# A change to a kernel

A Trainium2 kernel in Tile. Each change is traced through the code before it is run; then its result is given, and at the end why.

## The inputs

From the reference program:

~~~python
kernel_name = 'mk_xattn_seq_d4_seqx_r4_43d468'
~~~

The reference program's inputs, by name, type and shape:

~~~text
x: float32 [32, 112, 256]
ctx_1024: float32 [32, 375, 256]
L0_xattn_wq: float32 [1024, 256]
L0_xattn_wk: float32 [256, 256]
L0_xattn_wv: float32 [256, 256]
L0_xattn_wo: float32 [256, 1024]
L0_xattn_gq: float32 [256]
L0_xattn_gkv: float32 [256]
L1_xattn_ln1_g: float32 [256]
L1_xattn_ln1_b: float32 [256]
L1_xattn_ln2_g: float32 [256]
L1_xattn_ln2_b: float32 [256]
L1_xattn_ln3_g: float32 [256]
L1_xattn_ln3_b: float32 [256]
L1_xattn_a1_wq: float32 [256, 256]
L1_xattn_a1_wk: float32 [256, 256]
L1_xattn_a1_wv: float32 [256, 256]
L1_xattn_a1_wo: float32 [256, 256]
L1_xattn_a1_bo: float32 [256]
L1_xattn_a2_wq: float32 [256, 256]
L1_xattn_a2_wk: float32 [256, 256]
L1_xattn_a2_wv: float32 [256, 256]
L1_xattn_a2_wo: float32 [256, 256]
L1_xattn_a2_bo: float32 [256]
L1_xattn_ff_w1: float32 [256, 2048]
L1_xattn_ff_b1: float32 [2048]
L1_xattn_ff_w2: float32 [1024, 256]
L1_xattn_ff_b2: float32 [256]
L1_xattn_d_q1: float32 [1]
L1_xattn_d_k1: float32 [1]
L1_xattn_d_v1: float32 [1]
L1_xattn_d_w1: float32 [1]
L1_xattn_d_q2: float32 [1]
L1_xattn_d_k2: float32 [1]
L1_xattn_d_v2: float32 [1]
L1_xattn_d_w2: float32 [1]
L2_xattn_ln1_w: float32 [256]
L2_xattn_ln1_b: float32 [256]
L2_xattn_ln2_w: float32 [256]
L2_xattn_ln2_b: float32 [256]
L2_xattn_Wq: float32 [16, 64, 256]
L2_xattn_Wk: float32 [16, 64, 256]
L2_xattn_Wv: float32 [16, 64, 256]
L2_xattn_Wproj: float32 [256, 1024]
L2_xattn_bproj: float32 [256]
L2_xattn_W1: float32 [1024, 256]
L2_xattn_b1: float32 [1024]
L2_xattn_W2: float32 [256, 1024]
L2_xattn_b2: float32 [256]
L3_xattn_mq_w: float32 [16, 256, 16]
L3_xattn_mq_b: float32 [16, 16]
L3_xattn_mk_w: float32 [16, 256, 16]
L3_xattn_mk_b: float32 [16, 16]
L3_xattn_mv_w: float32 [16, 256, 16]
L3_xattn_mv_b: float32 [16, 16]
L3_xattn_m_proj_w: float32 [256, 256]
L3_xattn_m_proj_b: float32 [256]
L3_xattn_cq_w: float32 [16, 256, 16]
L3_xattn_cq_b: float32 [16, 16]
L3_xattn_ck_w: float32 [16, 256, 16]
L3_xattn_ck_b: float32 [16, 16]
L3_xattn_cv_w: float32 [16, 256, 16]
L3_xattn_cv_b: float32 [16, 16]
L3_xattn_c_proj_w: float32 [256, 256]
L3_xattn_c_proj_b: float32 [256]
L3_xattn_f_w1: float32 [256, 1024]
L3_xattn_f_b1: float32 [1024]
L3_xattn_f_w2: float32 [1024, 256]
L3_xattn_f_b2: float32 [256]
L3_xattn_ln1_g: float32 [256]
L3_xattn_ln1_b: float32 [256]
L3_xattn_ln2_g: float32 [256]
L3_xattn_ln2_b: float32 [256]
L3_xattn_ln3_g: float32 [256]
L3_xattn_ln3_b: float32 [256]
~~~

## The kernel

This version passes the check below. Parts that the changes do not touch are left out, as marked.

~~~python
from contextlib import ExitStack, nullcontext
import concourse.bass as bass
import concourse.tile as tile
from concourse import mybir
from concourse.masks import make_identity
from concourse._compat import with_exitstack
F32 = mybir.dt.float32
F32R = mybir.dt.float32r
BF16 = mybir.dt.bfloat16
AF = mybir.ActivationFunctionType
ALU = mybir.AluOpType
AX = mybir.AxisListType
PSUM = bass.MemoryType.PSUM
DRAM = bass.MemoryType.DRAM
S = 112
# ... lines 16 to 22 left out
SWEEPS = ["l0x", "l1s", "l1x", "l1f", "l2x", "l2f", "l3s", "l3x", "l3f"]
PAIRS = [("l0x", "l1s"), ("l1x", "l1f"), ("l2x",), ("l2f", "l3s"), ("l3x", "l3f")]
SPAN = dict(l0x=26, l1s=8, l1x=14, l1f=8, l2x=38, l2f=6, l3s=11, l3x=20, l3f=6)
GB = 2
class Slot:
    def __init__(self, a, r=None, b=None, c=None):
        self.st = [a, r, b, c, None]
class Unit:
    def __init__(self):
        self.atoms, self.slots = [], []
        self.needs = ()
class Weights(dict):
# ... lines 35 to 39 left out
    return passes * max(n, 2 * m) / 2.4
class Kern:
    BUFS = dict(w=8, x=11, xh=4, ki=6, s1=9, sm=32, ot=7, pp2=4, k3=11, h=3, qs=2, k6=5)
    PBUFS = dict(sc=3, ps1=4, acc=1)
    LAGS = dict(
        l0x=[0, 1, 3, 4, 7],
        l1s=[0, 1, 3, 4, 5],
        l1x=[0, 1, 3, 6, 7],
        l1f=[0, 1, 5, 0, 3],
        l2x=[0, 1, 2, 3, 3],
        l2f=[0, 0, 0, 0, 0],
        l3s=[0, 0, 1, 2, 2],
        l3x=[0, 1, 3, 4, 4],
        l3f=[0, 4, 1, 4, 3],
    )
    LEAD = dict(
        l0x=dict(load=11, stats=10, apply=6, cload=11, cstats=8, cut=8, ctrans=5, q=4, k=[2, -2], v=-1),
        l1s=dict(load=5, stats=5, apply=3, q=2, k=2, v=1),
        l1x=dict(load=17, stats=12, apply=10, cload=14, cut=14, q=8, apart=[2, -1], k=4, v=-1, v2=[-2, -4, -6, -7], again=-7),
# ... lines 59 to 65 stand in the diff
    EARLY = 4
    HORIZON = dict(l0x=8, l1s=8, l1x=11, l1f=11, l2x=16, l2f=1, l3s=19, l3x=14, l3f=9)
    PARTS = dict(l0x=3, l1s=3, l1x=3, l1f=6, l2x=3, l2f=3, l3s=2, l3x=1, l3f=4)
    SCTAG = dict(l1x=("ps1", "sc"), l3x=("sc", "sc"))
    TWICE = ()
    SHARE = {
        ("l0x", "copy"): (1, 0, 0), ("l0x", "xn"): (0, 1, 2), ("l0x", "ohi"): (0, 1, 0), ("l0x", "prob"): (0, 1, 7),
        ("l0x", "split"): (0, 1, 1),
        ("l1s", "clip"): (0, 1, 1), ("l1s", "vcopy"): (0, 1, 0), ("l1s", "round"): (0, 1, 1), ("l1s", "rest"): (0, 1, 3),
        ("l1s", "exp4"): (2, 1, 0), ("l1s", "xn"): (0, 1, 2),
        ("l1x", "rest"): (0, 1, 2), ("l1x", "round"): (0, 1, 1), ("l1x", "raw"): (2, 1, 0),
        ("l1x", "ctx"): (1, 1, 0),
        ("l1f", "rest"): (0, 1, 2), ("l1f", "lower"): (0, 1, 2), ("l1f", "raw"): (1, 2, 0), ("l1f", "split"): (0, 1, 2),
        ("l1f", "gate"): (1, 0, 0), ("l1f", "upper"): (0, 2, 1),
        ("l2x", "split"): (1, 1, 0), ("l2x", "vcopy"): (1, 2, 0), ("l2x", "ohi"): (1, 1, 0), ("l2x", "copy"): (2, 1, 0),
        ("l2x", "raw"): (1, 1, 0), ("l2x", "rest"): (0, 1, 1),
        ("l2f", "rest"): (0, 1, 1), ("l2f", "upper"): (0, 1, 1), ("l2f", "relu"): (1, 0, 0),
        ("l3s", "raw"): (2, 1, 0), ("l3s", "qhi"): (1, 2, 0), ("l3s", "prob4"): (0, 1, 2), ("l3s", "copy"): (1, 0, 0),
        ("l3s", "ohi"): (1, 1, 0), ("l3s", "rest"): (0, 1, 3), ("l3s", "vcopy"): (2, 1, 0),
        ("l3x", "raw"): (0, 1, 0), ("l3x", "rest"): (0, 1, 3), ("l3x", "split"): (1, 1, 1), ("l3x", "xn"): (0, 1, 1),
        ("l3x", "ohi"): (1, 1, 0),
        ("l3f", "split"): (1, 1, 0), ("l3f", "relu"): (1, 0, 0), ("l3f", "lower"): (0, 1, 3), ("l3f", "xn"): (0, 1, 1),
        ("l3f", "rest"): (0, 1, 0), ("l3f", "raw"): (3, 1, 0),
    }
    SHARES = dict(
        split=(0, 1, 0), rest=(0, 0, 1), copy=(1, 1, 0), vcopy=(1, 1, 0), norm=(0, 0, 1), prob=(0, 0, 1), prob4=(0, 0, 1), round=(2, 3, 0), gate=(1, 1, 0),
        upper=(1, 0, 0), lower=(0, 0, 1), xn=(0, 1, 0), zero=(0, 0, 1), ctx=(0, 1, 0), crest=(0, 0, 1), wide=(0, 1, 0), qhi=(1, 0, 0), qlo=(0, 0, 1),
        fk=(1, 0, 0), clip=(0, 1, 0),
        raw=(1, 0, 0), ohi=(1, 0, 0), khi=(1, 0, 0), whi=(1, 0, 0), relu=(0, 1, 0), exp4=(1, 0, 0), sq=(1, 0, 0),
    )
    def __init__(self, ctx, tc, A, out, B, sweeps):
        self.tc, self.nc, self.A, self.out, self.B = tc, tc.nc, A, out, B
        self.sweeps = sweeps
        self.uid = 0
        self.cp = ctx.enter_context(tc.tile_pool(name="cp", bufs=1))
        self.wp = ctx.enter_context(tc.tile_pool(name="wp", bufs=1))
        self.sp = ctx.enter_context(tc.tile_pool(name="sp", bufs=1))
        self.pp = ctx.enter_context(tc.tile_pool(name="pp", bufs=1, space=PSUM))
# ... lines 104 to 110 stand in the diff
        make_identity(nc, self.ident)
        self.identb = c("identb", [128, 128], BF16)
        make_identity(nc, self.identb)
        self.nhalf = c("nhalf", [128, 4], F32)
        nc.gpsimd.memset(self.nhalf, -0.5)
        self.magic = c("magic", [128, 1], F32)
        nc.gpsimd.memset(self.magic, MAGIC)
        self.evod = c("evod", [128, 2], F32)
        nc.gpsimd.memset(self.evod, 0.0)
        for e in range(2):
            nc.vector.tensor_reduce(
                self.evod[:, e : e + 1], self.ident.rearrange("p (a b d) -> p a b d", b=2, d=16)[:, :, e, :], AX.XY, ALU.add
            )
        self.biases = c("biases", [128, D], F32R)
        self.parity = c("parity", [128, 2], F32)
        self.pick = c("pick", [128, 8], F32R)
        pick = c("pick_", [128, 8], F32)
        nc.vector.tensor_reduce(pick, self.ident.rearrange("p (n b) -> p n b", b=2)[:, :8, :], AX.X, ALU.add)
# ... lines 129 to 140 left out
    def t(self, shape, dt, tag, bufs=None):
        self.uid += 1
        return self.sp.tile(shape, dt, tag=tag, name=f"{tag}_{self.uid}", bufs=bufs or self.BUFS[tag])
    def ps(self, shape, tag="ps1", dt=F32):
        self.uid += 1
        return self.pp.tile(shape, dt, tag=tag, name=f"{tag}_{self.uid}", bufs=self.PBUFS[tag])
    def dram(self, shape, dt, tag, bufs):
        self.uid += 1
        return self.dp.tile(shape, dt, tag=tag, name=f"{tag}_{self.uid}", bufs=bufs)
# ... lines 150 to 167 left out
    def scale(self, kind, out, in_, by, plus=None):
        e = self.turn(kind)
        if e == 0:
            kw = {} if plus is None else dict(bias=self.magic[: in_.shape[0]] if plus is MAGIC else plus)
            self.nc.scalar.activation(out, in_, AF.Identity, scale=by, **kw)
        elif plus is not None:
            (self.nc.vector if e == 1 else self.nc.gpsimd).tensor_scalar(out, in_, by, plus, ALU.mult, ALU.add)
        elif e == 1:
            self.nc.vector.tensor_scalar(out, in_, by, None, ALU.mult)
        else:
            self.nc.gpsimd.tensor_scalar(out, in_, by, 1.0, ALU.mult, ALU.mult)
# ... lines 179 to 185 left out
    def split(self, src, hi, lo, kinds=("split", "rest")):
        self.copy(kinds[0], hi, src)
        self.eng(kinds[1]).tensor_tensor(lo, src, hi.bitcast(F32), ALU.subtract)
# ... lines 189 to 193 left out
    PARITY = ["L3_xattn_" + p + n for p in "mc" for n in ("wq", "wk", "q_b", "k_b")]
    def vec(self, name, ncol):
        t = self.t([128, ncol], F32, "vec_" + name, 1)
        if name in self.PARITY:
            a = self.A[name].rearrange("(m j d) -> j d m", j=2, d=16)
            for j in range(2):
                self.early.append(lambda j=j: self.nc.sync.dma_start(t[:, j : j + 1], a[j].unsqueeze(2)))
            return t
        self.early.append(lambda: self.nc.sync.dma_start(t, self.A[name].rearrange("(c p) -> p c", p=128)))
        return t
    def vectors(self, n=None):
        while self.early and n != 0:
            if n is None or self.lastq is None:
                self.early.pop(0)()
                continue
            with self.tc.issue_after(self.lastq.ins):
                self.early.pop(0)()
            n -= 1
    BIAS = dict(
        l1s="L1_xattn_a1_bo", l1x="L1_xattn_a2_bo", l1f="L1_xattn_ff_b2", l2x="L2_xattn_bproj", l2f="L2_xattn_b2",
        l3s="L3_xattn_m_proj_b", l3x="L3_xattn_c_proj_b", l3f="L3_xattn_f_b2",
    )
    def load_biases(self):
        nc = self.nc
        self.zeros = self.dram([128, 8 * S], F32, "zeros", 1)
# ... lines 219 to 227 left out
        nc.vector.tensor_scalar(raw, hi.bitcast(F32), self.parity[:, 0:1], None, ALU.mult)
        nc.vector.scalar_tensor_tensor(self.biases, lo, self.parity[:, 1:2], raw, ALU.mult, ALU.add)
# ... lines 230 to 234 left out
    def scalar(self, name):
        t = self.t([128, 1], F32, "s_" + name, 1)
        self.early.append(lambda: self.nc.sync.dma_start(t, self.A[name].partition_broadcast(128)))
        return t
    FIRST = tuple("L0_xattn_" + n for n in ("wk", "wv", "wq"))
    def wtile(self, r, *parts):
# ... lines 241 to 243 left out
        for pi, (key, src, k0, kc, n0, n, *by) in enumerate(parts):
            by = by[0] if by else 1.0
            for q, m in [(q, m) for q in range(kc) for m in range(0, n, 256)]:
                def load(first=pi == 0 and q == 0 and m == 0, o=o, kc=kc, src=src, k=k0 + q, m=m, n0=n0, n=n):
                    if first:
                        self.uid += 1
                        box["w"] = self.wp.tile([128, 2048], F32R, tag="w", name=f"w_{self.uid}", bufs=self.BUFS["w"])
                    v = box["w"][:, o : o + kc * n * 2].rearrange("p (k h n) -> p k h n", k=kc, h=2)
                    a = self.A[src].rearrange("(k p) n -> p k n", p=128)
                    raw = self.t([128, 256], F32, "k3" if src in self.FIRST else "xh")
                    self.lastw = self.nc.sync.dma_start(raw, a[:, k, n0 + m : n0 + m + 256])
                    return v, raw
                def cut(v, raw, q=q, m=m, src=src, key=key, done=q == kc - 1 and m + 256 >= n, by=by):
                    if by != 1.0:
                        self.nc.vector.tensor_scalar(raw, raw, by, None, ALU.mult)
                    hi, lo = v[:, q, 0, m : m + 256], v[:, q, 1, m : m + 256]
                    if src in self.PARITY:
# ... lines 261 to 265 left out
                chunks.append((load, cut))
            o += kc * n * 2
        return chunks
    def rtile(self, r, key, src, kc, n0, n):
        def load():
            self.uid += 1
            v = self.wp.tile([128, kc, n], F32, tag="w", name=f"w_{self.uid}", bufs=self.BUFS["w"])
            self.nc.sync.dma_start(v, self.A[src].rearrange("(k p) n -> p k n", p=128)[:, :, n0 : n0 + n])
# ... lines 274 to 276 left out
        return [(load, cut)]
    def weights(self, s):
        p = "L%s_xattn_" % s[1]
# ... lines 280 to 282 left out
        if s == "l0x":
            at += [self.wtile(r, ("k", p + "wk", 0, 2, 0, 256), ("v", p + "wv", 0, 2, 0, 256))] + wide("q", "wq", 1024) + deep("o", "wo")
        elif s == "l2x":
# ... lines 286 to 289 left out
        elif s[2] in "sx":
            p += {"l1s": "a1_", "l1x": "a2_", "l3s": "m", "l3x": "c"}[s]
            part = lambda z, f=1.0: (z, p + "w" + z, 0, 2, 0, 256, f)
            q = part("q", 0.25 if s[1] == "3" else 1.0)
            if s == "l3x" and self.early_kv():
                at.append(self.wtile(r, q, part("o")))
            else:
                at += [self.wtile(r, q, part("k")), self.wtile(r, part("v"), part("o"))]
            if s == "l1x":
                at += [self.wtile(r, (("v2", i), "L2_xattn_wv", 0, 2, i * 512, 512)) for i in range(2) if self.early_v(2 * i)]
            if s == "l3s" and self.early_kv():
                at.append(self.wtile(r, ("k2", "L3_xattn_cwk", 0, 2, 0, 256), ("v2", "L3_xattn_cwv", 0, 2, 0, 256)))
        elif s == "l1f":
            at += [self.rtile(r, ("1", i), p + "ff_w1", 2, i * 1024, 1024) for i in (1, 0)]
            at.append(self.rtile(r, "2", p + "ff_w2", 8, 0, 256))
# ... lines 305 to 314 left out
    def load_x(self, s, b):
# ... lines 316 to 319 left out
        src = self.A["x"][b] if i == 0 else self.xd[i - 1, b]
        if i == 0 and b >= GB:
            with self.tc.issue_after(self.lastw.ins):
                self.nc.sync.dma_start(x, src)
            return x
        self.later(lambda: self.nc.sync.dma_start(x, src))
        return x
    def later(self, f):
        if self.wait is None:
            f()
        else:
            self.wait.append(f)
# ... lines 332 to 336 left out
    def store_x(self, s, b, x):
# ... lines 338 to 342 left out
        else:
            d = self.dram([S, D], F32, f"xd{b}", 2)
# ... lines 345 to 350 left out
    def square(self, out, x, p):
# ... lines 352 to 356 left out
        st = self.t([p, 6], F32, "sm")
# ... lines 358 to 360 left out
        nc.vector.scalar_tensor_tensor(out, mv[:, 0:1], mv[:, 0:1], mv[:, 1:2], ALU.mult, ALU.add)
# ... lines 362 to 374 left out
    def norm_apply(self, xs, mv, r, g, bias, rms, raw=False):
        nc, gb = self.nc, len(xs)
        W = gb * S
        pst = self.ps([128, 2, W])
        for i in range(gb):
# ... lines 380 to 382 left out
            else:
                self.eng("xn").tensor_scalar(xh, xs[i], mv[:, i, 0:1], r[:S, i : i + 1], ALU.subtract, ALU.mult)
            for k in range(2):
                nc.tensor.transpose(pst[:, k, i * S : (i + 1) * S], xh[:, k * 128 : (k + 1) * 128], self.ident[:S, :S])
        if raw:
            h = self.t([128, 2, W], F32, "h")
# ... lines 389 to 391 left out
        h = self.t([128, 2, 2, W], F32R, "h")
        for k in range(2):
            if bias is None:
                self.scale("raw", h[:, k, 0, :], pst[:, k, :], g[:, k : k + 1])
                nc.vector.scalar_tensor_tensor(
                    h[:, k, 1, :], pst[:, k, :], g[:, k : k + 1], h[:, k, 0, :].bitcast(F32), ALU.mult, ALU.subtract
                )
                continue
            raw = self.t([128, W], F32, "xh")
# ... lines 401 to 403 left out
    def norm_atoms(self, s, b0, gb, st, g, bias, rms=False, raw=False):
        L = self.LEAD[s]
        def load():
            st["x"] = [self.load_x(s, b0 + i) for i in range(gb)]
        def stats():
            st["mv"], st["r"] = self.norm_stats(st["x"], rms)
        def apply():
            st["h"] = self.norm_apply(st["x"], st["mv"], st["r"], g, bias, rms, raw)
        return [(L["load"], 0, load), (L["stats"], 0, stats), (L["apply"], gb * 200, apply)]
    def kept(self, b):
        return self.cd.get(b)
    def early_v(self, qd):
        return qd < self.EARLY and "l1x" in self.sweeps and "l2x" in self.sweeps
    def early_kv(self):
        return "l3s" in self.sweeps and "l3x" in self.sweeps
    def values_atoms(self, s, b, wd, st):
        L = self.LEAD[s]
        r = []
        for qd in [qd for qd in range(4) if self.early_v(qd)]:
            z = {}
            def part(a0, na, qd=qd, z=z):
                if a0 == 0:
                    z["v"] = self.t([TB, 3, 256], F32, "k3")
                w = wd["v2", qd // 2]
                self.v64(lambda k, i: w[:, k, i, (qd % 2) * 256 : (qd % 2) * 256 + 256], st["c"], z["v"], a0, na)
                if a0:
                    d = self.vd[b, qd] = self.dram([TB, 3, 256], F32, f"vd{b}_{qd}", 1)
                    self.later(lambda: self.nc.sync.dma_start(d, z["v"]))
            r.append((L["v2"][qd], mm_cost(256, TB, 12), lambda part=part: part(0, 2)))
            r.append((L["v2"][qd], mm_cost(256, TB, 6), lambda part=part: part(2, 1)))
        return r
    def kv_atoms(self, s, b, wd, kb):
        nc = self.nc
        L = self.LEAD[s]
        st = {}
        def load():
            st["c"] = o = self.t([128, 2, 2, TE], F32R, "k6")
            nc.sync.dma_start(o.bitcast(F32), self.kept(b).bitcast(F32))
        def keep_v(v):
            d = self.v3[b] = self.dram([2, TB, 768], F32, f"v3_{b}", 1)
# ... lines 444 to 446 left out
        return (
            [(L["c2"], 0, load)]
            + self.qk_atoms(L["k2"], lambda: wd["k2"], lambda: lambda k, q: st["c"][:, k, q, :], TE, False, False, kb, None, f"k3_{b}", lambda d: self.k3.update({b: d}))
            + self.v_atoms(L["v2"], lambda: wd["v2"], lambda k, q, a: st["c"][:, k, q, a * TB : (a + 1) * TB], blocks, None, None, keep_v)
        )
    def ctx_atoms(self, s, b, c):
        nc = self.nc
        L = self.LEAD[s]
        def load():
# ... lines 456 to 460 left out
        def cut():
            c["c"] = o = self.t([128, 2, 2, TE], F32R, "k6")
# ... lines 463 to 467 left out
            if s != self.sweeps[-1]:
                d = self.dram([128, 2, 2, TE], F32R, f"cd{b}", 1)
                nc.sync.dma_start(d.bitcast(F32), o.bitcast(F32))
                self.cd[b] = d
        return [(L["cload"], 0, load), (L["cut"], 0, cut)]
    def ctx_norm_atoms(self, s, b, g, c):
        nc = self.nc
        L = self.LEAD[s]
        def load():
            c["cf"] = cf = self.t([TB, 3, D], F32, "k3")
            nc.sync.dma_start(cf, self.A["ctx"][b].rearrange("(a p) d -> p a d", p=TB))
        def stats():
# ... lines 480 to 486 left out
        def apply():
# ... lines 488 to 490 left out
        def trans():
            cf = c["cf"]
            c["c"] = o = self.t([128, 2, 2, TE], F32R, "k6")
            nc.gpsimd.memset(o[:, :, :, T:TE].bitcast(F32), 0.0)
            for k in range(2):
# ... lines 496 to 499 left out
                nc.vector.scalar_tensor_tensor(
                    o[:, k, 1, :T], pst[:, :T], g[:, k : k + 1], o[:, k, 0, :T].bitcast(F32), ALU.mult, ALU.subtract
                )
        return [(L["cload"], 0, load), (L["cstats"], 0, stats), (L["cut"], 0, apply), (L["ctrans"], 600, trans)]
# ... lines 504 to 563 left out
    def q64(self, w, h, W):
        nc = self.nc
        pq = self.ps([128, 2, W])
# ... lines 567 to 569 left out
        hl = self.t([128, 2, 2, W], F32R, "h")
        self.scale("whi", hl[:, :, 0, :], pq, 0.125)
        nc.vector.scalar_tensor_tensor(hl[:, :, 1, :], pq, 0.125, hl[:, :, 0, :].bitcast(F32), ALU.mult, ALU.subtract)
        qs = self.t([128, 4, 2, W], F32R, "qs")
        for j in range(2):
            for o in range(2):
                self.lastq = nc.sync.dma_start(qs[64 * o : 64 * o + 64, j::2, :, :].bitcast(F32), hl[64 * j : 64 * j + 64].bitcast(F32))
# ... lines 577 to 597 left out
    def cross64(self, s, wd, gvec, bvec, gqa, gkv=None):
        nc, B, gb = self.nc, self.B, GB
        W = gb * S
        units = []
        wq = lambda qd: lambda k, i, c: wd["q", qd // 2][:, k, i, (qd % 2) * 256 + c * 128 : (qd % 2) * 256 + c * 128 + 128]
        if gqa:
            wk = lambda qd: lambda k, i, m: wd["k"][:, k, i, m * 128 : m * 128 + 128]
            wv = lambda qd: lambda k, i: wd["v"][:, k, i, :]
        else:
            wk = lambda qd: lambda k, i, m: wd["k", qd // 2][:, k, i, (qd % 2) * 256 + m * 128 : (qd % 2) * 256 + m * 128 + 128]
            wv = lambda qd: lambda k, i: wd["v", qd // 2][:, k, i, (qd % 2) * 256 : (qd % 2) * 256 + 256]
        for b0 in range(0, B, gb):
            g = {}
            cx = [{} for _ in range(gb)]
            for qd in range(4):
                for i in range(gb):
                    units.append(self.unit64(s, b0, i, qd, gb, W, g, cx[i], wd, wq(qd), wk(qd), wv(qd), gqa, gkv, gvec, bvec))
        return units
    def unit64(self, s, b0, i, qd, gb, W, g, cx, wd, wq, wk, wv, gqa, gkv, gvec, bvec):
        nc = self.nc
        L = self.LEAD[s]
        u = Unit()
        st = {}
        bs = slice(i * S, (i + 1) * S)
        first = qd == 0
        kv = st if not gqa else cx
        if first and i == 0:
            u.needs = [b0 + e for e in range(gb)]
            u.atoms += self.norm_atoms(s, b0, gb, g, gvec, bvec, gqa)
        if first:
            u.atoms += self.ctx_norm_atoms(s, b0 + i, gkv, cx) if gqa else self.ctx_atoms(s, b0 + i, cx)
        if i == 0:
            u.atoms.append((L["q"], mm_cost(W, 128, 12), lambda: g.update({("q", qd): self.q64(wq, g["h"], W)})))
# ... lines 631 to 637 left out
        if not gqa or first:
            for m in range(2):
                u.atoms.append((L["k"][m], mm_cost(TE, 128, 6), lambda m=m: kv.update({("k", m): self.k64(wk, cx["c"], m)})))
            if not gqa and self.early_v(qd):
                u.atoms.append((L["vload"], 0, vload))
            else:
                u.atoms.append((L["v"], mm_cost(256, TB, 12), lambda: vproj(0, 2)))
                u.atoms.append((L["v"], mm_cost(256, TB, 6), lambda: vproj(2, 1)))
        def mk(m):
            z = {}
            def a():
                qs = g["q", qd]
                scs = []
                for j in range(2):
                    sc = self.ps([S, 512], "sc")
                    scs.append(sc)
                    hd = 2 * m + j
                    kk = kv["k", qd // 2][:, qd % 2, :] if gqa else kv["k", m][:, j, :]
                    for q in range(2):
                        nc.tensor.matmul(sc[:, :TE], qs[:, hd, q, bs], kk, start=q == 0, stop=q == 1)
                z["p"], z["sm"] = self.softmax(scs, T)
            def b():
                if not gqa:
                    st["pt", m] = self.t([TB, 2, 3 * S], F32, "k3")
                elif m == 0:
                    pt = self.t([TB, 2, 2, 3 * S], F32, "k6")
                    st["pt"], st["pt", 0], st["pt", 1] = pt, pt[:, 0], pt[:, 1]
                self.transpose_p(z["p"], st["pt", m])
            def c():
# ... lines 667 to 670 left out
                for mm in range(1 if gqa else 2):
                    for a in range(3):
                        ta = slice(a * S, (a + 1) * S)
                        for j in range(2):
                            hd = qd if gqa else 2 * mm + j
                            o = av[64 * j : 64 * j + 64]
                            nc.tensor.matmul(
                                o if gqa else o[:, mm, :],
                                vq[:, a, hd * 64 : hd * 64 + 64],
# ... lines 680 to 692 left out
                    self.bias_mm(s, g["acc"])
            for c in range(2):
                ch = 2 * qd + c
                wo = wd["o", ch // 4]
                self.mm3(
                    g["acc"][:, i, :], lambda q: st["ot"][:, q, c, :], lambda q: wo[:, ch % 4, q, :],
                    ch == 0 and i == 0 and s not in self.BIAS, ch == 7 and i == gb - 1,
                )
            if qd == 3 and i == gb - 1:
                self.residual(s, b0, g)
        u.slots[-1].st[4] = proj
        return u
    def residual(self, s, b0, g):
        for e, x in enumerate(g["xr" if s in self.AGAIN else "x"]):
            self.nc.vector.tensor_tensor(x, g["acc"][:, e, :], x, ALU.add)
            self.store_x(s, b0 + e, x)
    def keys_out(self, hl, W, tag, bufs):
        d = self.dram([2, 2, 16, 8, W], F32R, tag, bufs)
# ... lines 711 to 716 stand in the diff
        src = d.rearrange("q j d m n -> (q j d) m n")
        for ti, t in enumerate(ts):
            for u in range(2):
                self.nc.sync.dma_start(t[64 * u : 64 * u + 64].bitcast(F32), src[:, ti * n : (ti + 1) * n, :].bitcast(F32))
        return lambda m: ts[m // n][:, m % n, :]
    def queries_out(self, hl, s):
        ds = self.dqs.setdefault(s, [])
        if len(ds) < 3:
            d = self.dram([GB, 2, 2, 2, 16, 8, S], F32R, f"dq_{s}_{len(ds)}", 1)
            for i in range(GB):
                self.nc.sync.dma_start(d[i].rearrange("z q j d m n -> (z q j d) (m n)").bitcast(F32), self.zeros)
        else:
            d = ds.pop(0)
        ds.append(d)
        for i in range(GB):
            for j in range(2):
                o = d[i, j, :, j].rearrange("q d m n -> (d m) q n")
                self.nc.sync.dma_start(o.bitcast(F32), hl[j][:, :, i * S : (i + 1) * S].bitcast(F32))
        return d
    def queries_in(self, d, i):
        t = self.t([128, 2, 8, S], F32R, "qs")
        for q in range(2):
            src = d[i, :, q].rearrange("z j d m n -> (j d) z (m n)").bitcast(F32)
            for u in range(2):
                o = 64 * q + 32 * u
                self.nc.sync.dma_start(t[o : o + 32].rearrange("p z m n -> p z (m n)").bitcast(F32), src)
        return lambda hd: t[:, hd % 2, hd // 2, :]
    def queries_apart(self, i, c, bs):
        t = self.t([128, 8, S], BF16, "pp2")
        self.nc.gpsimd.tensor_tensor(
            t,
            i[:, c, bs].unsqueeze(1).to_broadcast([128, 8, S]),
            self.own.unsqueeze(2).to_broadcast([128, 8, S]),
            ALU.mult,
# ... lines 751 to 759 left out
    def qk_atoms(self, lead, w, src, W, isq, quant, prm, put, tag=None, keep=None, apart=False):
        nc = self.nc
        z = {}
        def half(c):
            if quant and c == 0:
                both = isq and not apart
                z["i"] = self.t([128, 2, 2, W] if both else [128, 2, W], BF16, "ot" if isq else "ki")
            pq = self.ps([128, W])
            for k in range(2):
                self.mm3(pq, lambda i: w()[:, k, i, c * 128 : (c + 1) * 128], lambda i: src()(k, i), k == 0, k == 1)
            if quant:
                f = self.fkq(pq, prm, [128, W])
                if isq and not apart:
                    for e in range(2):
                        nc.vector.tensor_scalar(z["i"][:, c, e, :], f, -MAGIC, self.evod[:, e : e + 1], ALU.add, ALU.mult)
                else:
                    nc.vector.tensor_scalar(z["i"][:, c, :], f, -MAGIC, None, ALU.add)
            else:
                z["hl", c] = hl = self.t([128, 2, W], F32R, "k3")
                hi, lo = hl[:, 0, :], hl[:, 1, :]
                by = prm[:, c : c + 1]
                self.shift("qhi", hi, pq, by)
                nc.vector.scalar_tensor_tensor(lo, pq, by, hi.bitcast(F32), ALU.add, ALU.subtract)
        def fin():
            if not quant:
# ... lines 785 to 790 stand in the diff
                    keep(d)
                else:
                    put(self.keys_in(d, W))
            elif isq:
                i = z["i"]
                put(i if apart else lambda hd: i[32 * (hd % 8 // 2) : 32 * (hd % 8 // 2) + 32, hd // 8, hd % 2, :])
            else:
                i = z["i"]
                put(lambda hd: i[:, hd // 8, :])
        cost = mm_cost(W, 128, 6)
        return [(lead, cost, lambda: half(0)), (lead, cost, lambda: half(1)), (lead, 0, fin)]
    def v_atoms(self, lead, w, lhs, blocks, inv, put, keep=None):
        nc = self.nc
        z = {}
        nb = len(blocks)
        R = blocks[0][1]
        def part(a0, na):
            if a0 == 0:
                if inv is not None:
# ... lines 810 to 829 left out
        def fin():
            if keep:
                keep(z["v"])
            else:
                put(self.v_of(z["v"], blocks))
        cost = mm_cost(256, R, 6)
        r = [(lead, cost * min(2, nb), lambda: part(0, min(2, nb)))]
        if nb > 2:
            r.append((lead, cost, lambda: part(2, 1)))
        return r + [(lead, 0, fin)]
    def v_of(self, v, blocks):
        return lambda a, hd: v[(hd // 4) % 2][: blocks[a][1], a, 4 * (hd // 8) + hd % 4, :]
    def attn16(self, s, wd, gvec, bvec, quant, self_attn, qb=None, kb=None, vb=None, dl=None):
        B, gb = self.B, GB
        units = []
        for b0 in range(0, B, gb):
            g = {}
            for i in range(gb):
                units.append(self.unit16(s, b0, i, gb, g, wd, quant, self_attn, qb, kb, vb, dl, gvec, bvec))
        return units
    def unit16(self, s, b0, i, gb, g, wd, quant, self_attn, qb, kb, vb, dl, gvec, bvec):
        nc = self.nc
        W = gb * S
        bs = slice(i * S, (i + 1) * S)
        L = self.LEAD[s]
        u = Unit()
        st = {}
        both = int(quant and self_attn)
        apart = quant and not self_attn
        hs = lambda: g["h"]
        if self_attn:
            blocks = [(0, S)]
            lhs = lambda k, q, a: g["h"](k, q)[:, bs]
        else:
            blocks = [(0, 128), (128, 128), (256, T - 256)] if quant else [(a * TB, TB) for a in range(3)]
            lhs = lambda k, q, a: st["c"][:, k, q, blocks[a][0] : blocks[a][0] + blocks[a][1]]
            if quant or not self.early_kv():
                u.atoms += self.ctx_atoms(s, b0 + i, st)
        nb = len(blocks)
        if i == 0:
            u.needs = [b0 + e for e in range(gb)]
            u.atoms += self.norm_atoms(s, b0, gb, g, gvec, bvec)
        wk, wq, wv = (lambda key: lambda: wd[key])("k"), (lambda key: lambda: wd[key])("q"), (lambda key: lambda: wd[key])("v")
        if not self_attn and not quant and self.early_kv():
            b = b0 + i
            def kload():
                st["k"] = self.keys_in(self.k3[b], TE)
            def vload():
                v = [self.t([TB, 3, 8, 32], F32, "k3") for _ in range(2)]
                for q in range(2):
                    nc.sync.dma_start(v[q].rearrange("p a h d -> p (a h d)"), self.v3[b][q])
                st["v"] = self.v_of(v, blocks)
            u.atoms += [(L["kload"], 0, kload), (L["vload"], 0, vload)]
        elif not self_attn:
            cs = lambda: lambda k, q: st["c"][:, k, q, :]
            u.atoms += self.qk_atoms(L["k"], wk, cs, TE, False, quant, dl["ik"] if quant else kb, lambda f: st.update(k=f))
# ... lines 886 to 897 stand in the diff
            u.atoms += self.values_atoms(s, b0 + i, wd, st)
        if s == "l3s" and self.early_kv():
            u.atoms += self.kv_atoms(s, b0 + i, wd, self.kb)
        def av(heads, pt, first, octets, ahead=True):
            if first:
                st["av"] = self.ps([128, 2, S])
            o = st["av"]
            turn = list(enumerate(heads))
            if ahead and nb > 1:
                turn = turn[2:] + turn[:2]
            with self.tc.high_priority(offset=400) if ahead else nullcontext():
                for a in range(nb):
                    for n, hd in turn:
                        r = hd % 4
                        oc = hd // 8 if both else 0
                        odd = hd // 4 % 2
                        nc.tensor.matmul(
                            o[32 * r : 32 * r + 32, oc, :],
                            st["v"](a, hd),
# ... lines 917 to 921 left out
            if octets:
# ... lines 923 to 927 left out
                if quant:
                    self.scale("ohi", hi, o, dl["so"])
                    nc.vector.scalar_tensor_tensor(lo, o, dl["so"], hi.bitcast(F32), ALU.mult, ALU.subtract)
# ... lines 931 to 934 left out
        def pair(pr):
            z = {}
            qd, m = pr // 2, pr % 2
            def a():
                scs = []
                for j in range(2):
                    sc = self.ps([S, 512], self.SCTAG[s][j])
                    scs.append(sc)
                    if quant:
                        hd = 2 * pr + j
                        q, k = st["q", hd // 8][:, hd % 8, :], st["k"](hd)
# ... lines 946 to 948 left out
                z["p"], z["sm"] = self.softmax(scs, T, dl["sc"][:S] if quant else None)
                if quant:
                    z["sm"] = self.times(z["sm"], 2, dl["dw"])
            def r():
                if not quant:
# ... lines 954 to 960 left out
            def b():
                if quant:
# ... lines 963 to 969 left out
            def c():
                if m == 0 or qd % 2 == 0 and s in self.TWICE:
                    return
                for qq in (qd - 1, qd) if s in self.TWICE else (qd,):
                    heads, ocs = range(4 * qq, 4 * qq + 4), [qq // 2] if qq % 2 else []
                    if quant:
                        with self.tc.issue_after(self.mark[s].ins):
                            av(heads, lambda a, r: st["pt", qq][: blocks[a][1], 3 * r + a, :], qq % 2 == 0, ocs, False)
                    else:
                        av(heads, lambda a, r: st["pt", qq, r // 2][:, r % 2, a * S : (a + 1) * S], qq % 2 == 0, ocs)
            return Slot(a, r, b, c)
        def quad(qd):
            z = {}
            heads = [2 * qd, 2 * qd + 1, 8 + 2 * qd, 9 + 2 * qd] if quant else [8 * (qd // 2) + qd % 2 + 2 * i for i in range(4)]
            def a():
                sc = self.ps([S, 4, S], "sc")
                if not quant:
                    nc.tensor.matmul(sc, self.identb[:S, :S], self.mask.unsqueeze(1).to_broadcast([S, 4, S]), start=True, stop=False)
                for j, hd in enumerate(heads):
                    if quant:
# ... lines 990 to 996 stand in the diff
                    z["sm"] = self.times(z["sm"], 4, dl["dw"])
            def r():
                p, rs = z["p"], self.recip(z["sm"], 4)
                if not quant:
                    self.eng("prob4").tensor_tensor(p, p, rs.unsqueeze(2).to_broadcast([S, 4, S]), ALU.mult)
                    return
                z["pq"] = pq = self.t([S, 4, 128], BF16, "s1")
                nc.gpsimd.memset(pq[:, :, S:], 0.0)
                self.quant_p(p, rs, pq[:, :, :S])
            def b():
                if quant:
                    z["pt"] = pt = self.t([128, 4, S], BF16, "s1")
                    nc.sync.dma_start_transpose(pt, z["pq"].rearrange("p h t -> p (h t)"))
                    return
                pst = self.ps([128, 4, S])
                for j in range(4):
                    nc.tensor.transpose(pst[:S, j, :], z["p"][:, j, :], self.ident[:S, :S])
                z["pt"] = self.t([S, 4, S], F32, "pp2")
                self.copy("copy", z["pt"], pst[:S])
            def c():
                pt = z["pt"]
                if quant:
# ... lines 1019 to 1038 left out
        if s in self.AGAIN:
            u.atoms.append((L["again"], 0, lambda: st.update(xr=self.load_x(s, b0 + i))))
        return u
    def ff(self, s, wd, gvec, bvec, b1, glu):
        return [self.unitff(s, b0, GB, wd, gvec, bvec, b1, glu) for b0 in range(0, self.B, GB)]
    def unitff(self, s, b0, gb, wd, gvec, bvec, b1, glu):
        nc = self.nc
        W = gb * S
        L = self.LEAD[s]
# ... lines 1048 to 1050 left out
        u.atoms += self.norm_atoms(s, b0, gb, g, gvec, bvec, raw=glu)
        def up(ch):
            pf = self.ps([128, W])
# ... lines 1054 to 1062 left out
        def gate(c):
            if c == 0:
                g["g"] = self.t([128, 8, W], F32, "qs")
            pf = up(c + 8)
            self.shift("gate", g["g"][:, c, :], pf, b1[:, c + 8 : c + 9])
        if glu:
            for c in range(8):
                u.atoms.append((L["gate"] + 7 - c, mm_cost(W, 0, 8), lambda c=c: gate(c)))
            u.atoms.append((L["gelu"], 0, lambda: nc.scalar.activation(g["g"], g["g"], AF.Gelu)))
        def mk(c):
            z = {}
            def a():
# ... lines 1075 to 1078 left out
                uu = self.t([128, W], F32, "s1")
                if glu:
                    nc.vector.scalar_tensor_tensor(uu, pf, b1[:, c : c + 1], g["g"][:, c, :], ALU.add, ALU.mult)
# ... lines 1082 to 1084 left out
                ul = z["ul"] = self.t([128, 2, W], F32R, "ot")
# ... lines 1086 to 1098 left out
                    )
                if c == 7:
                    self.residual(s, b0, g)
            return Slot(a, None, b)
        u.slots = [mk(c) for c in range(8)]
        if s in self.AGAIN:
            u.atoms.append((L["again"], 0, lambda: g.update(xr=[self.load_x(s, b0 + i) for i in range(gb)])))
        return u
    def deltas(self, i):
        nc = self.nc
        d = {k: self.scalar(f"L1_xattn_d_{k}{i}") for k in "qkvw"}
        r = {"dw": d["w"]}
        one = lambda nm: self.t([128, 1], F32, nm + i, 1)
        for k in "qkv":
            r["i" + k] = one("i" + k)
        r["sc"] = one("sc")
        r["so"] = one("so")
        def f():
            for k in "qkv":
# ... lines 1118 to 1124 stand in the diff
        if s == "l0x":
            return self.cross64(s, wd, self.vec(n + "gq", 2), None, True, self.vec(n + "gkv", 2))
        if s == "l2x":
            return self.cross64(s, wd, self.vec(n + "ln1_w", 2), self.vec(n + "ln1_b", 2), False)
        if s in ("l1s", "l1x"):
            q = "1" if s == "l1s" else "2"
            return self.attn16(
                s, wd, self.vec(f"{n}ln{q}_g", 2), self.vec(f"{n}ln{q}_b", 2), True, q == "1", dl=self.deltas(q)
            )
        if s in ("l3s", "l3x"):
            q, p = ("1", "m") if s == "l3s" else ("2", "c")
# ... lines 1136 to 1142 stand in the diff
            )
        b = {"l1f": ("ln3_g", "ln3_b", "ff_b1"), "l2f": ("ln2_w", "ln2_b", "b1"), "l3f": ("ln3_g", "ln3_b", "f_b1")}[s]
        return self.ff(
            s, wd, self.vec(n + b[0], 2), self.vec(n + b[1], 2), self.vec(n + b[2], 16 if s == "l1f" else 8), s == "l1f"
        )
    def order(self, units):
        ev = []
        t0 = 0.0
        pairs = [[s for s in p if s in self.sweeps] for p in PAIRS]
        done, last = 0.0, 0
        for p in [p for p in pairs if p]:
            dur = sum(SPAN[s] for s in p)
            t0 = max(t0, done - self.OVER.get(p[0], 1e9))
            if len(p) == 1 or last == 1:
                ev += [(t0, -1, 0, k, None, Slot(lambda: None)) for k in range(self.PAUSE)]
            last = len(p)
            for q, s in enumerate(p):
                n = sum(len(u.slots) for u in units[s])
                off = max(GB * dur + self.DELAY[s] * dur, done + self.GAP - t0) if q else 0.0
                k = 0
                for ui, u in enumerate(units[s]):
                    for sl in u.slots:
                        ev.append((t0 + off + dur * self.B * k / n, self.sweeps.index(s), ui, k, s, sl))
                        k += 1
            t0 += dur * self.B
            done = t0 + off
        ev.sort(key=lambda e: e[:4])
        return [(e[4], e[2], e[5]) for e in ev]
# ... lines 1171 to 1177 stand in the diff
        units = {}
        for s in self.sweeps:
            units[s] = self.sweep_units(s, ws[s][1])
            if s == self.sweeps[0]:
                self.vectors()
        slots = self.order(units)
        begin, end = {}, {}
        for k, (s, ui, _) in enumerate(slots):
            if s is None:
                continue
            begin.setdefault((s, ui), k)
            end[s, ui] = k
        first = {s: begin[s, 0] for s in self.sweeps}
        mine = {s: [k for k, e in enumerate(slots) if e[0] == s] for s in self.sweeps}
        due = {}
        for s in self.sweeps:
            for n, k in enumerate(mine[s]):
                for q in range(1, 5):
                    m = n + self.LAGS[s][q]
                    j = mine[s][m] if m < len(mine[s]) else mine[s][-1] + m - len(mine[s]) + 1
                    due.setdefault(j, []).append((q, k))
        for j in due:
            due[j].sort()
        after = {s: max(j for j in due if any(slots[k][0] == s for _, k in due[j])) + 1 for s in self.sweeps}
        atoms = {}
        for s in self.sweeps:
            n, at = 0, []
            for u in units[s]:
                for q, (lead, cost, f) in enumerate(u.atoms):
                    m = n - lead
                    d = mine[s][m] if 0 <= m < len(mine[s]) else mine[s][0] + m if m < 0 else mine[s][-1] + m - len(mine[s]) + 1
                    at.append((d, m, len(at), cost, f, u.needs if cost == 0 and lead == self.LEAD[s]["load"] else ()))
                n += len(u.slots)
            atoms[s] = sorted(at, key=lambda e: e[:3])
        wq = {s: [(k == 0,) + c for tl in ws[s][0] for k, c in enumerate(tl)] for s in self.sweeps}
        free_at = {}
        for s in self.sweeps:
# ... lines 1215 to 1222 left out
            elif s == "l2x":
# ... lines 1224 to 1226 left out
            elif not (s == "l3x" and self.early_kv()):
# ... lines 1228 to 1235 left out
        def load_w(s):
# ... lines 1237 to 1240 left out
            held.append((ct, ld()))
# ... lines 1242 to 1250 left out
        def settle(k, s):
            at = atoms[s]
# ... lines 1253 to 1255 left out
        def ahead(k):
            r = []
            for s in self.sweeps:
                for d, _, _, cost, _, needs in atoms[s]:
                    if d > k + self.HORIZON[s] or cost == 0 and (d > k or needs):
                        break
                    r.append((d, cost, s))
            return sorted(r, key=lambda e: e[0])
        def fill(k, share):
            nonlocal budget
            budget += share
            while budget > 0:
                q = [e for e in ahead(k) if e[1]]
                if not q:
                    break
                s = q[0][2]
                budget -= q[0][1]
                settle(k, s)
                self.cur = s
# ... lines 1275 to 1284 stand in the diff
            for s in self.sweeps:
                settle(k, s)
            need, parts = 0.0, 3
            if k < len(slots):
                s, ui, sl = slots[k]
                while s and atoms[s] and atoms[s][0][0] <= k:
                    assert all(self.have_x(s, b) for b in atoms[s][0][5]), (s, ui)
                    self.cur = s
                    atoms[s].pop(0)[4]()
                cut_w()
                for z in self.sweeps:
                    if wq[z]:
                        if not wq[z][0][0] or free_w > 0:
                            load_w(z)
                        break
                acc, parts = 0.0, self.PARTS.get(s, 3)
                for d, c, _ in ahead(k):
                    acc += c
                    need = max(need, acc / max(1, d - k))
# ... lines 1304 to 1315 left out
        assert not any(atoms.values())
# ... lines 1317 to 1319 left out
def layout(inputs):
# ... lines 1321 to 1328 left out
    for k in ("wq", "wk", "wv", "wo"):
# ... lines 1330 to 1345 left out
    for k in "qkv":
        r[n + "w" + k] = I[n + "W" + k].reshape(1024, 256).T
# ... lines 1348 to 1362 left out
def kernel(**inputs):
# ... lines 1364 to 1370 left out
    for name, a in layout(inputs).items():
        arrays[f"in_{name}_dram"] = a
        A[name] = nc.dram_tensor(f"in_{name}_dram", a.shape, _mybir.dt.from_np(a.dtype), kind="ExternalInput").ap()
# ... lines 1374 to 1378 left out
~~~

## The check

Each version is built for the chip and then run in the instruction-level simulator with its race detector on. The run must end, and the outputs must be finite and agree with the reference within bounds. A version can fail by a data race, a semaphore race, a deadlock, NaN or inf, wrong values, a read of memory that it has not written, or a refusal by the build. The simulator fills memory that was never written with NaN and refuses most reads of bytes that still belong to an earlier tile. Tile gives a tile its slot at its first write; tiles of one tag take their slots in the order in which the code first writes them, while other ready work may be reordered; a deadlock over slots is found when the kernel is built.

## Change 1, to the kernel above

~~~diff
--- before.py
+++ after.py
@@ -59,7 +59,7 @@
         l1f=dict(load=13, stats=11, apply=10, gate=2, gelu=1, again=-3),
         l2x=dict(load=10, stats=7, apply=6, cload=11, cut=7, q=4, k=[1, 1], v=0, vload=2),
         l2f=dict(load=6, stats=5, apply=3),
-        l3s=dict(load=10, stats=8, apply=7, q=7, qload=3, k=6, v=3, c2=4, k2=1, v2=1),
+        l3s=dict(load=10, stats=8, apply=7, q=7, qload=3, k=6, v=3, c2=7, k2=1, v2=1),
         l3x=dict(load=16, stats=11, apply=10, cload=13, cut=12, q=9, qload=4, k=8, v=6, kload=8, vload=4),
         l3f=dict(load=3, stats=3, apply=2),
     )
@@ -104,7 +104,7 @@
         self.dp = ctx.enter_context(tc.tile_pool(name="dp", bufs=1, space=DRAM))
         nc = self.nc
         self.turns, self.cur, self.wait = {}, None, None
-        self.early, self.lastq = [], None
+        self.early, self.then, self.lastq = [], [], None
         self.dqs = {}
         c = lambda name, shape, dt: self.cp.tile(shape, dt, name=name, tag=name)
         self.ident = c("ident", [128, 128], F32)
@@ -711,6 +711,19 @@
         for j in range(2):
             self.nc.sync.dma_start(d[:, j].rearrange("q d m n -> (d m) q n").bitcast(F32), hl[j].bitcast(F32))
         return d
+    def keys_out_apart(self, hl, tag, bufs):
+        d = self.dram([GB, 2, 2, 16, 8, S], F32R, tag, bufs)
+        for i in range(GB):
+            for j in range(2):
+                o = d[i, :, j].rearrange("q d m n -> (d m) q n")
+                self.nc.sync.dma_start(o.bitcast(F32), hl[j][:, :, i * S : (i + 1) * S].bitcast(F32))
+        return d
+    def keys_in_apart(self, d, i):
+        t = self.t([128, 8, S], F32R, "k6")
+        src = d[i].rearrange("q j d m n -> (q j d) (m n)")
+        for u in range(2):
+            self.nc.sync.dma_start(t[64 * u : 64 * u + 64].rearrange("p m n -> p (m n)").bitcast(F32), src.bitcast(F32))
+        return lambda m: t[:, m, :]
     def keys_in(self, d, W):
         n = 4
         ts = [self.t([128, n, W], F32R, "k6") for _ in range(8 // n)]
@@ -785,6 +798,9 @@
                 hl = [z["hl", 0], z["hl", 1]]
                 if isq:
                     put(self.queries_out(hl, self.cur))
+                    return
+                if apart:
+                    put(self.keys_out_apart(hl, f"dk{W}", 3))
                     return
                 d = self.keys_out(hl, W, tag or f"dk{W}", 1 if tag else 3)
                 if keep:
@@ -886,12 +902,14 @@
         if i == 0:
             u.atoms += self.qk_atoms(L["q"], wq, hs, W, True, quant, dl["iq"] if quant else qb, lambda f: g.update(q=f), apart=apart)
             if self_attn:
-                u.atoms += self.qk_atoms(L["k"], wk, hs, W, False, quant, dl["ik"] if quant else kb, lambda f: g.update(k=f))
+                u.atoms += self.qk_atoms(L["k"], wk, hs, W, False, quant, dl["ik"] if quant else kb, lambda f: g.update(k=f), apart=not quant)
         if apart:
             for c in range(2):
                 u.atoms.append((L["apart"][c], 0, lambda c=c: st.update({("q", c): self.queries_apart(g["q"], c, bs)})))
         if not quant:
             u.atoms.append((L["qload"], 0, lambda: st.update(q=self.queries_in(g["q"], i))))
+            if self_attn:
+                u.atoms.append((L["qload"], 0, lambda: st.update(k=self.keys_in_apart(g["k"], i))))
         if self_attn or quant or not self.early_kv():
             u.atoms += self.v_atoms(L["v"], wv, lhs, blocks, dl["iv"] if quant else None, lambda f: st.update(v=f))
         if s == "l1x":
@@ -990,7 +1008,7 @@
                         r = slice(32 * (hd % 8 // 2), 32 * (hd % 8 // 2) + 32)
                         q, k = g["q"](hd)[:, bs], g["k"](hd)[r, bs]
                     else:
-                        q, k = st["q"](hd), g["k"](hd // 2)[:, bs]
+                        q, k = st["q"](hd), st["k"](hd // 2)
                     self.mark[s] = nc.tensor.matmul(sc[:, j, :], q, k, start=quant, stop=quant or j == 3)
                 z["p"], z["sm"] = self.softmax4(sc, dl["sc"][:S] if quant else None)
                 if quant:
@@ -1118,7 +1136,7 @@
                 nc.vector.reciprocal(r["i" + k], d[k])
             nc.vector.scalar_tensor_tensor(r["sc"], d["q"], 0.25, d["k"], ALU.mult, ALU.mult)
             nc.vector.tensor_tensor(r["so"], d["w"], d["v"], ALU.mult)
-        self.early.append(f)
+        self.then.append(f)
         return r
     def sweep_units(self, s, wd):
         n = f"L{s[1]}_xattn_"
@@ -1136,7 +1154,7 @@
             if s == "l3s" and self.early_kv():
                 self.kb = self.vec(n + "ck_b", 2)
             qb = self.vec(f"{n}{p}q_b", 2)
-            self.early.append(lambda: self.nc.vector.tensor_scalar(qb, qb, 0.25, None, ALU.mult))
+            self.then.append(lambda: self.nc.vector.tensor_scalar(qb, qb, 0.25, None, ALU.mult))
             return self.attn16(
                 s, wd, self.vec(f"{n}ln{q}_g", 2), self.vec(f"{n}ln{q}_b", 2), False, q == "1",
                 qb=qb, kb=None if s == "l3x" and self.early_kv() else self.vec(f"{n}{p}k_b", 2), vb=self.vec(f"{n}{p}v_b", 2),
@@ -1171,7 +1189,7 @@
     DELAY = dict(l1s=3, l1f=5, l3s=3, l3f=2)
     GAP = 30.0
     PAUSE = 4
-    OVER = dict(l2x=0.0, l3x=34.0)
+    OVER = dict(l2x=0.0, l3x=51.0)
     def run(self):
         self.xd, self.cd, self.vd, self.k3, self.v3, self.mark = {}, {}, {}, {}, {}, {}
         ws = {s: self.weights(s) for s in self.sweeps}
@@ -1275,10 +1293,13 @@
                 atoms[s].pop(0)[4]()
                 settle(k, s)
         for k in range(max(max(due), len(slots)) + 1):
-            if 8 <= k < 40:
+            if 8 <= k < 44:
                 self.vectors(2)
+            if k == 48:
+                self.vectors()
+                for f in self.then:
+                    f()
             if k == 40:
-                self.vectors()
                 cut_w()
                 self.load_biases()
             free_w += free_at.get(k, 0)
~~~

### Trace

**Step 1. The diff, hunk by hunk.**
- `LEAD["l3s"]`: `c2` goes from 4 to 7, so the `k6` tile reloaded from `self.kept(b)` is written earlier.
- `__init__`: a new Python list `self.then`.
- `keys_out_apart`: DRAM tile `[GB,2,2,16,8,S]` with one region per batch, four DMAs. `keys_in_apart`: a `k6` tile `[128,8,S]` filled by two DMAs.
- `fin` in `qk_atoms`: the query branch returns early; a new `apart` branch stores keys.
- `unit16`: l3s keys use `apart=not quant`, and a per-unit load fills `st["k"]` at lead `qload`.
- `quad`: the key operand becomes `st["k"](hd // 2)`.
- `deltas`: `f` is appended to `self.then`, no longer to `self.early`.
- `sweep_units`: the 0.25 scaling of `qb` moves to `self.then`.
- `OVER["l3x"]`: 34 to 51.
- `run`: `vectors(2)` runs for k = 8..43; the full flush and `self.then` run at k = 48; `load_biases` stays at 40.

**Step 2. Key store and load for l3s.** Each `hl[j]` is `[128,2,W]` with W = 224. The slice `i*S:(i+1)*S` gives `[128,2,112]`. The destination `d[i,:,j]` rearranges to (16·8 = 128, 2, 112), the same extent. Over j = 0,1 and the axis q, every element of `d[i]` is written. The load reads (2·2·16 = 64, 8·112 = 896) into partitions 0..63 and 64..127, so all 128 partitions are filled. Does `st["k"](m)` have the old shape? The old one was `ts[..][:, bs]`, `[128,112]`; the new one is `t[:, m, :]`, also `[128,112]`, in F32R. The shapes agree.

**Step 3. Branches of `fin`.** For l3s queries, `isq` is true and the new `return` follows `queries_out`, as the control flow requires. For l3s keys, `apart=True` and `quant` False reach `keys_out_apart`. For l1s, `apart=not quant` is False, so the quantised path is unchanged. For the early l3x keys from `kv_atoms`, `apart` defaults to False, so `keys_out` and `keep` still apply. Closed by those conditions.

**Step 4. `k6` slots.** An l3s key tile takes 8·112·4 = 3584 bytes per partition. A context tile is `[128,2,2,TE]`. Slots take the maximum of the tag, and `keys_in` already allocates `[128,4,TE]`, the same number of elements as the context tile. No growth appears if TE ≥ 224; TE is at least 3·S under the printed `TB`/block use, though its definition is left out. The ordering risk with `c2=7` concerns l3s, long after the place treated next.

**Step 5. What `self.then` holds.** In `deltas`, `f` writes `r["iq"]`, `r["ik"]`, `r["iv"]` by `nc.vector.reciprocal(r["i" + k], d[k])`, and also `r["sc"]` and `r["so"]`. The tiles themselves come from `self.t([128, 1], F32, nm + i, 1)`, which writes nothing. Therefore `f` is their only printed writer. Previously it stood in `early`, immediately behind the four scalar loads. For l1s that was two `vec` loads, four scalars, then `f`: the seventh entry. At two per k from k = 8 it was issued at k = 11. It is now issued at k = 48.

**Step 6. Question: is any of these tiles read before k = 48?** The first pair is `("l0x","l1s")`, with dur = 26 + 8 = 34 and t0 = 0. For l1s, `off = max(GB*dur + DELAY*dur, done + GAP - t0)` = max(68 + 102, 30) = 170. An l0x unit has slots `mk(m)`. The keys `st["pt",0]` and `st["pt",1]`, and `hd = 2*m + j` over four heads, give two slots per unit. With 4B units, n = 8B, so l0x slots are spaced 34/8 = 4.25. Slot 40 of l0x falls at 170 and sorts ahead of l1s by sweep index. The first l1s slot is index 41. The pair adds no pause, since its length is 2 and `last` is 0.

**Step 7. Atom times for l1s, first unit.** n = 0 and `d = mine[s][0] + m`, with m = -lead. Load and stats have d = 36; apply 38; q and k 39; v 40. The loop runs `while s and atoms[s] and atoms[s][0][0] <= k` for the slot's own sweep, so these are issued by k = 41, possibly somewhat sooner through `settle` or `fill`. All come before 48.

**Step 8. What those atoms read.** The q atom is built with `dl["iq"] if quant else qb`. In `half(0)`, `f = self.fkq(pq, prm, [128, W])` takes that tile as its parameter. The body of `fkq` is left out, but the tile reaches it for quantising. A printed reader independent of it is slot 41's `a()`, `self.softmax4(sc, dl["sc"][:S] if quant else None)`: it passes `sc`, which is also written only by `f`. `ik` at 39 and `iv` at 40 are passed the same way. Could the slot count be misjudged enough to rescue this? Reaching k ≥ 50 for the first l1s slot would need more than two slots per l0x unit, which the two `pt` keys contradict.

**Step 9. Could scheduling place the writer first?** Tile records dependencies from the order of the trace. A reciprocal traced at k = 48 comes after the reads at 39..41, so it is a write after read and is held behind them. The reads have no producer. The loads of `d[k]` are finished long before, but those are other tiles. The bytes of `iq` are unwritten when the l1s query quantisation reads them.

**Step 10. Remaining hunks.** `qb` scaling at 48 concerns l3s and l3x, whose slots lie after the l0x/l1s, l1x/l1f and l2x pairs, so it precedes its readers. `dw` is a direct DMA in `early`, issued at about k = 10, and is sound. `load_biases` at 40 reads left-out lines; its own loads are not in `then`. `vectors(2)` up to 43 only spreads DMAs. `OVER["l3x"]=51` moves l3x earlier over l3s; slot pressure there is possible, but comes much later.

**Step 11. Weighing.** The new l3s key path is well shaped. The certain fault is the move of `deltas`' `f` to k = 48, while the first l1s projections are issued at about 39 and its first softmax at 41. It holds on every schedule. The forecast is a read of never-written per-partition scalars (`iq`, `ik`, `sc`). A builder refusal is the lesser alternative.

Verdict before the run: it reads memory that it has not written, or goes out of bounds (chance of passing: 7 in 100).

### Result

The version read memory that it had not written, or went out of bounds.

~~~text
RuntimeError: Attempt to read data for sbuf tensor iq1_9_114 (id: 26) accessed memory that's uninitialized
~~~

## Trying a fix

Steps 5 to 9 found it: tile `iq1` of the message comes from `deltas("1")`, and `self.then.append(f)` traces its reciprocal at k = 48. A repair must trace `f` behind its scalar loads and ahead of l1s; the `early` queue does that for any `B`.

~~~diff
--- before.py
+++ after.py
@@ -1137,5 +1137,5 @@
             nc.vector.scalar_tensor_tensor(r["sc"], d["q"], 0.25, d["k"], ALU.mult, ALU.mult)
             nc.vector.tensor_tensor(r["so"], d["w"], d["v"], ALU.mult)
-        self.then.append(f)
+        self.early.append(f)
         return r
     def sweep_units(self, s, wd):
~~~

`f` again follows the four scalar loads, near k = 11, before the l1s query atom at about 39; the call for l1x is covered too. The `qb` scaling stays in `then`, ahead of its l3 readers, with everything else of the change. A second fault, later in the run, may have been hidden until now; l3s key tiles, `c2=7` and `OVER` of 51 together press on the five `k6` slots. A deadlock over those slots would have been found when change 1 was built, and none is shown by the printed lines. Chance of passing: 77 in 100.

The patched version passed the check.

The run confirms that `f`, back in `early`, is traced before its readers: a cure, though the patched version was not run on a chip. It gives up the deferral of `f` for both `deltas` calls; the `qb` scaling stays in `then`, and no other printed place needs mending. The run also met no deadlock over `k6` with `c2=7` and 51 in `OVER`, but no run tested those hunks alone.

## Why change 1 failed

Tile orders accesses as they are traced, so a writer traced after its reader cannot supply it. The message shows the read without a write before it, and the printed loop shows the order of tracing. Before the change, the position of `f` in `early`, directly behind the scalar loads and drained from k = 8, protected these lines.

A chip would be harmed: the code would quantise with whatever bytes the scalar's place held (not run).

The trace in hindsight. The forecast before the first run was right, and steps 5 to 8 decided it. The deciding arithmetic of steps 6 and 7 holds on a recount.

Step 8 rested on the left-out body of `fkq`, and the message confirms that `iq` is read. Step 6 rested on two slots per l0x unit, whose list is left out. Step 4's "at least 3·S" for `TE` was a guess; its condition of 224 is met all the same, since the printed `blocks` need `T` above 256 and the slice `T:TE` puts `TE` at no less than `T`. Step 7's allowance for `fill` moves nothing before 36, because `ahead` breaks at the load atom due there.

To carry over. When setup code that writes constants is deferred to a fixed loop index, compute the earliest due index of each consumer, including its lead, and check that the write is traced first.
